# A change to a kernel

A Trainium2 kernel in Tile for eight cores. Each change is traced through the code before it is run; then its result is given, and at the end why.

## The inputs

From the reference program:

~~~python
kernel_name = 'mk_adj_resnorm_d4_adj_r2_7f3ae9'
~~~

The reference program's inputs, by name, type and shape, before any split over the cores:

~~~text
x: bfloat16 [8, 1500, 64]
adj: bfloat16 [8, 1500, 1500]
L0_gnn_kernel: bfloat16 [4, 64, 16]
L0_gnn_attention_kernel: bfloat16 [4, 64, 16]
L0_gnn_attention_kernel_2: bfloat16 [4, 64, 16]
L0_gnn_bias: bfloat16 [1, 1, 4, 16]
L2_gnn_weight: bfloat16 [64, 64]
L2_gnn_bias: bfloat16 [64]
~~~

## The kernel

This version passes the check below.

~~~python
import numpy as np
import concourse.bass as bass
import concourse.tile as tile
from concourse import mybir
from concourse.kernels.custom_comms.mesh import tile_mesh_allgather_device
F32 = mybir.dt.float32
BF16 = mybir.dt.bfloat16
F16 = mybir.dt.float16
ALU = mybir.AluOpType
ACT = mybir.ActivationFunctionType
AX = mybir.AxisListType
ET = mybir.EngineType
P = 125
T = 12
N = P * T
C = 3
TC = T // C
CW = P * TC
W = CW + 4
H = 4
D = 16
F = 64
BIG = 2048.0
EPS = 1e-5
GROUPS = [list(range(8))]
ACT_EVERY = 7
def input_shard_spec():
    m = ("core_a", "core_b", "hbm")
    return {"x": (m, None, None), "adj": (m, None, None)}
def kernel(tc, ins, outs):
    nc = tc.nc
    x_in, a_in, out = ins["x"], ins["adj"], outs[0]
    ident_np = np.zeros((P, 128), np.float32)
    ident_np[np.arange(P), np.arange(P)] = 1.0
    ident_d = nc.inline_tensor(ident_np, name="ident_c")
    with tc.sbuf_pool(name="const", bufs=1) as cp, tc.sbuf_pool(name="big", bufs=1) as bp:
        xb = cp.tile([P, T, F], BF16, name="xb")
        nc.sync.dma_start(out=xb[:].rearrange("p (c k) f -> p c k f", c=C), in_=x_in[0].rearrange("(c p k) f -> p c k f", c=C, k=TC))
        idf = cp.tile([P, 128], F32, name="idf")
        nc.gpsimd.dma_start(out=idf[:], in_=ident_d[:, :])
        kst = cp.tile([F, 3, H, D], BF16, name="kst")
        for i, nm in enumerate(("L0_gnn_attention_kernel", "L0_gnn_attention_kernel_2", "L0_gnn_kernel")):
            nc.scalar.dma_start(out=kst[:, i], in_=ins[nm].rearrange("h f d -> f h d"))
        an = []
        for t in range(T):
            a_t = bp.tile([P, N], BF16, name=f"an{t}")
            c, k = divmod(t, TC)
            nc.sync.dma_start(out=a_t[:], in_=a_in[0].rearrange("(c p k) j -> c k p j", c=C, k=TC)[c, k])
            an.append(a_t)
        bias0 = cp.tile([P, F], BF16, name="bias0")
        nc.sync.dma_start(out=bias0[:], in_=ins["L0_gnn_bias"].rearrange("a b h d -> (a b) (h d)").broadcast_to([P, F]))
        ww = cp.tile([128, F], BF16, name="ww")
        nc.sync.dma_start(out=ww[0:64], in_=ins["L2_gnn_weight"][:, :])
        nc.sync.dma_start(out=ww[64:128], in_=ins["L2_gnn_weight"][:, :])
        bias2 = cp.tile([P, F], BF16, name="bias2")
        nc.sync.dma_start(out=bias2[:], in_=ins["L2_gnn_bias"].rearrange("(a f) -> a f", a=1).broadcast_to([P, F]))
        kq = cp.tile([F, 2, H, 32], BF16, name="kq")
        nc.vector.memset(kq[:], 0.0)
        idb = cp.tile([P, 128], BF16, name="idb")
        nc.vector.tensor_copy(out=idb[:], in_=idf[:])
        id4 = cp.tile([P, 128], F16, name="id4")
        nc.vector.tensor_scalar(out=id4[:], in0=idf[:], scalar1=4.0, scalar2=None, op0=ALU.mult)
        nc.vector.tensor_copy(out=kq[:, :, :, 0:D], in_=kst[:, 0:2])
        epst = cp.tile([128, 1], F32, name="epst")
        nc.vector.memset(epst[:], EPS)
        mhalf = cp.tile([P, TC], F32, name="mhalf")
        nc.gpsimd.memset(mhalf[:], -0.5)
        fs = cp.tile([128, N + 4], F16, name="fs")
        fo = cp.tile([128, N + 4], F16, name="fo")
        ft = cp.tile([P, T, H, D + 1], F16, name="ft")
        xt = cp.tile([F, N], BF16, name="xt")
        nc.gpsimd.memset(fs[:, N:N + 4], 0.0)
        nc.gpsimd.memset(fo[:, N:N + 4], 0.0)
        nc.gpsimd.memset(ft[:, :, :, D:D + 1], 1.0)
        at, mt = [], []
        for c in range(C):
            a_c = bp.tile([P, T, W], BF16, name=f"at{c}")
            nc.gpsimd.memset(a_c[:, :, CW:W], 0.0)
            at.append(a_c)
            m_c = bp.tile([P, T, W], F16, name=f"mt{c}")
            nc.gpsimd.memset(m_c[:, :, CW:W], 0.0)
            mt.append(m_c)
        x0f = cp.tile([P, T, F], F32, name="x0f")
        x0h = cp.tile([P, T, F + 1], F16, name="x0h")
        nc.gpsimd.memset(x0h[:, :, F:F + 1], 1.0)
        dummy = cp.tile([P, 1], F32, name="dummy")
        def bc(ap, n):
            return ap.unsqueeze(2).to_broadcast([P, n, F])
        def layernorm(pool, y, n, o16, o32, tag, light=False):
            ve = nc.gpsimd if light else nc.vector
            s1 = pool.tile([P, n], F32, name="s1" + tag)
            nc.vector.reduce_sum(out=s1[:], in_=y, axis=AX.X)
            sq = pool.tile([P, n, F], F32, name="sq" + tag)
            if light:
                nc.gpsimd.tensor_tensor(out=sq[:], in0=y, in1=y, op=ALU.mult)
            else:
                nc.scalar.activation(out=sq[:], in_=y, func=ACT.Square)
            s2 = pool.tile([P, n], F32, name="s2" + tag)
            nc.vector.reduce_sum(out=s2[:], in_=sq[:], axis=AX.X)
            nm = pool.tile([P, n], F32, name="nm" + tag)
            ve.tensor_scalar(out=nm[:], in0=s1[:], scalar1=-1.0 / F, scalar2=0.0, op0=ALU.mult, op1=ALU.add)
            v = pool.tile([P, n], F32, name="v" + tag)
            ve.tensor_tensor(out=v[:], in0=s1[:], in1=nm[:], op=ALU.mult)
            ve.tensor_tensor(out=v[:], in0=v[:], in1=s2[:], op=ALU.add)
            rs = pool.tile([P, n], F32, name="rs" + tag)
            if light:
                nc.gpsimd.tensor_scalar(out=v[:], in0=v[:], scalar1=1.0 / F, scalar2=EPS, op0=ALU.mult, op1=ALU.add)
                nc.gpsimd.tensor_tensor(out=rs[:], in0=v[:], in1=mhalf[:, 0:n], op=ALU.pow)
            else:
                nc.scalar.activation(out=rs[:], in_=v[:], func=ACT.Sqrt, scale=1.0 / F, bias=epst[0:P])
                nc.vector.reciprocal(out=rs[:], in_=rs[:])
            yc = pool.tile([P, n, F], F32, name="yc" + tag)
            nc.gpsimd.tensor_tensor(out=yc[:], in0=y, in1=bc(nm[:], n), op=ALU.add)
            ve.tensor_tensor(out=o16, in0=yc[:], in1=bc(rs[:], n), op=ALU.mult)
            if o32 is not None:
                nc.gpsimd.tensor_tensor(out=o32, in0=yc[:], in1=bc(rs[:], n), op=ALU.mult)
        with tc.psum_pool(name="pm", bufs=1) as pm, tc.psum_pool(name="ps", bufs=6) as psp, \
                tc.sbuf_pool(name="wk", bufs=4) as wk, tc.sbuf_pool(name="we", bufs=8) as we, tc.sbuf_pool(name="lnp", bufs=2) as lnp:
            def flip(c, k, g, tp):
                t = c * TC + k
                for b in range(6):
                    cj, kj = divmod(6 * g + b, TC)
                    src = an[t][:].rearrange("i (c p k) -> i c k p", c=C, k=TC)[:, cj, kj, :]
                    nc.tensor.transpose(tp[:, b, 0:P], src, idb[:, 0:P])
            for g in range(3):
                tp = psp.tile([F, 4, 126], BF16, name="sc")
                for k in range(4):
                    nc.tensor.transpose(tp[:, k, 0:P], xb[:, 4 * g + k], idb[:, 0:P])
                nc.vector.tensor_copy(out=xt[:, g * CW:(g + 1) * CW].rearrange("f (k p) -> f k p", k=4), in_=tp[:, :, 0:P])
            for g in range(3):
                for i, dst in ((1, fo), (0, fs)):
                    pp = psp.tile([128, CW], F32, name="sc")
                    nc.tensor.matmul(pp[:], lhsT=kq[:, i].rearrange("f h d -> f (h d)"), rhs=xt[:, g * CW:(g + 1) * CW], start=True, stop=True)
                    nc.scalar.copy(out=dst[:, g * CW:(g + 1) * CW], in_=pp[:])
            for g in range(3):
                pp = psp.tile([P, 4, H, D], F32, name="sc")
                for k in range(4):
                    u = 4 * g + k
                    nc.tensor.matmul(pp[:, k].rearrange("p h d -> p (h d)"), lhsT=xt[:, u * P:(u + 1) * P], rhs=kst[:, 2].rearrange("f h d -> f (h d)"), start=True, stop=True)
                nc.vector.tensor_copy(out=ft[:, 4 * g:4 * g + 4, :, 0:D], in_=pp[:])
            for k in range(TC):
                for g in range(2):
                    tp = psp.tile([P, 6, 126], BF16, name="sc")
                    flip(0, k, g, tp)
                    us, ks = slice(6 * g, 6 * g + 6), slice(k * P, (k + 1) * P)
                    nc.scalar.copy(out=at[0][:, us, ks], in_=tp[:, :, 0:P])
                    nc.vector.tensor_scalar(out=mt[0][:, us, ks], in0=tp[:, :, 0:P], scalar1=BIG, scalar2=-BIG, op0=ALU.mult, op1=ALU.add)
            units = [(c, u, h) for c in range(C) for u in range(T) for h in range(H)]
            groups = [units[i:i + 3] for i in range(0, len(units), 3)]
            GPC = len(groups) // C
            sct, rt, et, accs = {}, {}, {}, {}
            def on_act(q):
                return q % ACT_EVERY == ACT_EVERY - 1
            def scores(gi):
                for un in groups[gi]:
                    c, u, h = un
                    sc = psp.tile([128, 512], F32, name="sc")
                    sct[un] = sc
                    nc.tensor.matmul(sc[:, 0:W], lhsT=fo[32 * h:32 * h + 32, u * P:u * P + 128], rhs=fs[32 * h:32 * h + 32, c * CW:c * CW + W], start=True, stop=False, skip_group_check=True)
            def lrelu(un, q):
                c, u, h = un
                sc = sct[un]
                if on_act(q):
                    r = wk.tile([P, W], F16, name="r")
                    nc.scalar.activation(out=r[:], in_=sc[0:P, 0:W], func=ACT.Relu)
                    rt[un] = r
                else:
                    r = wk.tile([P, W], F16, name="r")
                    nc.vector.scalar_tensor_tensor(out=r[:], in0=sc[0:P, 0:W], scalar=0.0, in1=mt[c][:, u, :], op0=ALU.max, op1=ALU.add)
                    rt[un] = r
            def expo(un, q):
                c, u, h = un
                sc = sct[un]
                nc.tensor.matmul(sc[:, 0:W], lhsT=id4[:], rhs=rt[un][:], start=False, stop=True, skip_group_check=True)
                e = we.tile([P, W], BF16, name="e")
                if on_act(q):
                    e0 = wk.tile([P, W], BF16, name="e0")
                    nc.scalar.activation(out=e0[:], in_=sc[0:P, 0:W], func=ACT.Exp, scale=0.05)
                    nc.gpsimd.tensor_tensor(out=e[:], in0=e0[:], in1=at[c][:, u, :], op=ALU.mult)
                else:
                    nc.scalar.activation(out=e[:], in_=sc[0:P, 0:W], func=ACT.Exp, scale=0.05)
                et[un] = e
            def attend(un):
                c, u, h = un
                if c not in accs:
                    accs[c] = pm.tile([128, TC, H, D + 1], F32, name="acc")
                for k in range(TC):
                    nc.tensor.matmul(accs[c][:, k, h, :], lhsT=et[un][:, k * P:k * P + 128], rhs=ft[:, u, h, :], start=(u == 0 and h == 0 and k == 0), stop=(u == T - 1), skip_group_check=True)
            misc = {}
            def flips(c, s):
                k, g, hf = s // 4, (s // 2) % 2, s % 2
                if hf == 0:
                    misc[0] = pm.tile([P, 6, 126], BF16, name="misc")
                tp = misc[0]
                t = c * TC + k
                for b in range(3 * hf, 3 * hf + 3):
                    cj, kj = divmod(6 * g + b, TC)
                    src = an[t][:].rearrange("i (c p k) -> i c k p", c=C, k=TC)[:, cj, kj, :]
                    nc.tensor.transpose(tp[:, b, 0:P], src, idb[:, 0:P])
                if hf == 1:
                    us, ks = slice(6 * g, 6 * g + 6), slice(k * P, (k + 1) * P)
                    nc.vector.tensor_copy(out=at[c][:, us, ks], in_=tp[:, :, 0:P])
                    nc.gpsimd.tensor_scalar(out=mt[c][:, us, ks], in0=at[c][:, us, ks], scalar1=BIG, scalar2=-BIG, op0=ALU.mult, op1=ALU.add)
            def finish(c):
                last = c == C - 1
                ve = nc.vector if last else nc.gpsimd
                a = lnp.tile([P, TC, H, D + 1], F32, name="a")
                nc.scalar.copy(out=a[:], in_=accs[c][0:P])
                if last:
                    nc.scalar.activation(out=dummy[:], in_=a[:, 0, 0, 0:1], func=ACT.Sqrt, scale=0.0, bias=epst[0:P])
                den = lnp.tile([P, TC, H], F32, name="den")
                dv = a[:, :, :, D:D + 1].rearrange("p k h o -> p k (h o)")
                ve.tensor_scalar(out=den[:], in0=dv, scalar1=0.0, scalar2=1.0, op0=ALU.is_equal, op1=ALU.mult)
                ve.tensor_tensor(out=den[:], in0=den[:], in1=dv, op=ALU.add)
                nc.vector.reciprocal(out=den[:], in_=den[:])
                y = lnp.tile([P, TC, H, D], F32, name="y0")
                ve.tensor_tensor(out=y[:], in0=a[:, :, :, 0:D], in1=den[:].unsqueeze(3).to_broadcast([P, TC, H, D]), op=ALU.mult)
                y3 = y[:].rearrange("p k h d -> p k (h d)")
                xs = slice(c * TC, (c + 1) * TC)
                ve.tensor_tensor(out=y3, in0=y3, in1=bias0[:].unsqueeze(1).to_broadcast([P, TC, F]), op=ALU.add)
                if last:
                    nc.vector.scalar_tensor_tensor(out=y3, in0=y3, scalar=0.0, in1=xb[:, xs, :], op0=ALU.max, op1=ALU.add)
                else:
                    nc.gpsimd.tensor_scalar(out=y3, in0=y3, scalar1=0.0, scalar2=1.0, op0=ALU.max, op1=ALU.mult)
                    nc.gpsimd.tensor_tensor(out=y3, in0=y3, in1=xb[:, xs, :], op=ALU.add)
                layernorm(lnp, y3, TC, x0h[:, xs, 0:F], x0f[:, xs, :], "a", light=not last)
            with tc.manual_schedule(engines={ET.PE}):
                scores(0)
                pend = []
                for gi, grp in enumerate(groups):
                    q0 = 3 * gi
                    c = grp[0][0]
                    lrelu(grp[0], q0)
                    if gi > 0:
                        expo(groups[gi - 1][2], q0 - 1)
                        attend(groups[gi - 1][0])
                    lrelu(grp[1], q0 + 1)
                    expo(grp[0], q0)
                    if gi > 0:
                        attend(groups[gi - 1][1])
                    if gi + 1 < len(groups):
                        scores(gi + 1)
                    lrelu(grp[2], q0 + 2)
                    expo(grp[1], q0 + 1)
                    if gi > 0:
                        attend(groups[gi - 1][2])
                        if gi % GPC == 0:
                            finish(c - 1)
                    if c + 1 < C:
                        flips(c + 1, gi % GPC)
                lastg = groups[-1]
                expo(lastg[2], 3 * len(groups) - 1)
                for un in lastg:
                    attend(un)
            finish(C - 1)
        with tc.psum_pool(name="pl", bufs=1) as pl, tc.sbuf_pool(name="l1", bufs=1) as lp:
            HT = T // 2
            def stat(t, u):
                k = t % TC
                return at[t // TC][:, u, k * P:k * P + 128]
            a1 = [pl.tile([128, HT, F + 1], F32, name=f"a1_{i}") for i in range(2)]
            for u in range(T):
                for t in range(T):
                    nc.tensor.matmul(a1[t // HT][:, t % HT, :], lhsT=stat(t, u), rhs=x0h[:, u, :], start=(u == 0 and t % HT == 0), stop=(u == T - 1), skip_group_check=True)
            x1f = lp.tile([P, T, F], F32, name="x1f")
            x1h = lp.tile([P, T, F], F16, name="x1h")
            xbb = lp.tile([P, T, F], F32, name="xbb")
            for i in range(2):
                sl = slice(i * HT, (i + 1) * HT)
                dn = lp.tile([P, HT], F32, name=f"dn{i}")
                dz = lp.tile([P, HT], F32, name=f"dz{i}")
                nc.vector.tensor_scalar(out=dn[:], in0=a1[i][0:P, :, F], scalar1=1.0, scalar2=None, op0=ALU.add)
                nc.vector.tensor_scalar(out=dz[:], in0=dn[:], scalar1=0.0, scalar2=1.2e-38, op0=ALU.is_equal, op1=ALU.mult)
                nc.vector.tensor_add(out=dn[:], in0=dn[:], in1=dz[:])
                nc.vector.reciprocal(out=dn[:], in_=dn[:])
                y = lp.tile([P, HT, F], F32, name=f"y1{i}")
                nc.vector.tensor_tensor(out=y[:], in0=a1[i][0:P, :, 0:F], in1=x0f[:, sl], op=ALU.add)
                nc.vector.tensor_tensor(out=y[:], in0=y[:], in1=bc(dn[:], HT), op=ALU.mult)
                nc.vector.tensor_tensor(out=y[:], in0=y[:], in1=x0f[:, sl], op=ALU.add)
                layernorm(lp, y[:], HT, x1h[:, sl], x1f[:, sl], f"b{i}")
                nc.gpsimd.tensor_tensor(out=xbb[:, sl], in0=x1f[:, sl], in1=bias2[:].unsqueeze(1).to_broadcast([P, HT, F]), op=ALU.add)
            agg = lp.tile([128, N + 4], F16, name="agg")
            nc.gpsimd.memset(agg[:, N:N + 4], 0.0)
            a2 = [pl.tile([128, CW], F32, name=f"a2_{c}") for c in range(C)]
            for u in range(T):
                q = 64 * (u % 2)
                for c in range(C):
                    nc.tensor.matmul(a2[c][q:q + 64, :], lhsT=x1h[:, u, :], rhs=at[c][:, u, 0:CW], start=(u < 2), stop=(u >= T - 2), skip_group_check=True)
            for c in range(C):
                if c == 1:
                    nc.vector.tensor_copy(out=agg[:, c * CW:(c + 1) * CW], in_=a2[c][:])
                else:
                    nc.scalar.copy(out=agg[:, c * CW:(c + 1) * CW], in_=a2[c][:])
            o2 = [pl.tile([128, HT, F], F32, name=f"a1_{i}") for i in range(2)]
            x2f = lp.tile([P, T, F], F32, name="x2f")
            x2h = lp.tile([P, T, F], F16, name="x2h")
            for t in range(T):
                nc.tensor.matmul(o2[t // HT][:, t % HT, :], lhsT=agg[:, t * P:t * P + 128], rhs=ww[:], start=True, stop=True, skip_group_check=True)
            for i in range(2):
                sl = slice(i * HT, (i + 1) * HT)
                y = lp.tile([P, HT, F], F32, name=f"y2{i}")
                nc.vector.tensor_tensor(out=y[:], in0=o2[i][0:P], in1=xbb[:, sl], op=ALU.add)
                layernorm(lp, y[:], HT, x2h[:, sl], x2f[:, sl], f"c{i}")
            a3 = [pl.tile([128, HT, F], F32, name=f"a3_{i}") for i in range(2)]
            for u in range(T):
                for t in range(T):
                    nc.tensor.matmul(a3[t // HT][:, t % HT, :], lhsT=stat(t, u), rhs=x2h[:, u, :], start=(u == 0 and t % HT == 0), stop=(u == T - 1), skip_group_check=True)
            mine = lp.tile([128, T, F], BF16, name="mine")
            nc.gpsimd.memset(mine[96:128], 0.0)
            for i in range(2):
                sl = slice(i * HT, (i + 1) * HT)
                y = lp.tile([P, HT, F], F32, name=f"y3{i}")
                nc.vector.scalar_tensor_tensor(out=y[:], in0=a3[i][0:P], scalar=0.5, in1=x2f[:, sl], op0=ALU.is_gt, op1=ALU.add)
                layernorm(lp, y[:], HT, mine[0:P, sl], None, f"d{i}")
            every = lp.tile([128, 8, T * F], BF16, name="every")
            tile_mesh_allgather_device(tc, every[:], mine[:].rearrange("p t f -> p (t f)"), "R p f -> S p R f", replica_groups=GROUPS)
            for b in range(8):
                eng = nc.sync if b % 2 == 0 else nc.scalar
                eng.dma_start(out=out[b].rearrange("(c p k) f -> p c (k f)", c=C, k=TC), in_=every[0:P, b, :].rearrange("p (c g) -> p c g", c=C))
~~~

## The check

Each version is built for the chip and then run in the instruction-level simulator with its race detector on. The run must end, and the outputs must be finite and agree with the reference within bounds. A version can fail by a data race, a semaphore race, a deadlock, NaN or inf, wrong values, a read of memory that it has not written, or a refusal by the build. The simulator fills memory that was never written with NaN and refuses most reads of bytes that still belong to an earlier tile. Tile gives a tile its slot at its first write; tiles of one tag take their slots in the order in which the code first writes them, while other ready work may be reordered; a deadlock over slots is found when the kernel is built.

## Change 1, to the kernel above

~~~diff
--- before.py
+++ after.py
@@ -10,13 +10,16 @@
 ACT = mybir.ActivationFunctionType
 AX = mybir.AxisListType
 ET = mybir.EngineType
-P = 125
+P = 128
 T = 12
-N = P * T
+N = 1500
+J0 = [min(P * t, N - P) for t in range(T)]
+DUP = P * T - N
 C = 3
 TC = T // C
-CW = P * TC
-W = CW + 4
+CO = [0, 512, 1024]
+CW = [512, 512, N - 1024]
+NP = 1536
 H = 4
 D = 16
 F = 64
@@ -24,29 +27,34 @@
 EPS = 1e-5
 GROUPS = [list(range(8))]
 ACT_EVERY = 7
+AHEAD = 4
+NX = 1488
 def input_shard_spec():
     m = ("core_a", "core_b", "hbm")
     return {"x": (m, None, None), "adj": (m, None, None)}
 def kernel(tc, ins, outs):
     nc = tc.nc
     x_in, a_in, out = ins["x"], ins["adj"], outs[0]
-    ident_np = np.zeros((P, 128), np.float32)
-    ident_np[np.arange(P), np.arange(P)] = 1.0
+    ident_np = np.eye(P, dtype=np.float32)
     ident_d = nc.inline_tensor(ident_np, name="ident_c")
     with tc.sbuf_pool(name="const", bufs=1) as cp, tc.sbuf_pool(name="big", bufs=1) as bp:
         xb = cp.tile([P, T, F], BF16, name="xb")
-        nc.sync.dma_start(out=xb[:].rearrange("p (c k) f -> p c k f", c=C), in_=x_in[0].rearrange("(c p k) f -> p c k f", c=C, k=TC))
-        idf = cp.tile([P, 128], F32, name="idf")
+        nc.scalar.dma_start(out=xb[:, 0:TC], in_=x_in[0][0:TC * P].rearrange("(t p) f -> p t f", p=P))
+        kst = cp.tile([F, 3, H, D], BF16, name="kst")
+        idf = cp.tile([P, P], F32, name="idf")
         nc.gpsimd.dma_start(out=idf[:], in_=ident_d[:, :])
-        kst = cp.tile([F, 3, H, D], BF16, name="kst")
         for i, nm in enumerate(("L0_gnn_attention_kernel", "L0_gnn_attention_kernel_2", "L0_gnn_kernel")):
             nc.scalar.dma_start(out=kst[:, i], in_=ins[nm].rearrange("h f d -> f h d"))
-        an = []
-        for t in range(T):
-            a_t = bp.tile([P, N], BF16, name=f"an{t}")
-            c, k = divmod(t, TC)
-            nc.sync.dma_start(out=a_t[:], in_=a_in[0].rearrange("(c p k) j -> c k p j", c=C, k=TC)[c, k])
-            an.append(a_t)
+        nc.scalar.dma_start(out=xb[:, TC:T - 1], in_=x_in[0][TC * P:(T - 1) * P].rearrange("(t p) f -> p t f", p=P))
+        nc.scalar.dma_start(out=xb[:, T - 1], in_=x_in[0][N - P:N])
+        at, mt = [], []
+        for u in range(T):
+            at.append(bp.tile([P, NP], BF16, name=f"at{u}"))
+            mt.append(bp.tile([P, N], F16, name=f"mt{u}"))
+            nc.sync.dma_start_transpose(out=at[u][:, 0:NX], in_=a_in[0][0:NX, J0[u]:J0[u] + P])
+        tl = cp.tile([P, T, 16], BF16, name="tl")
+        nc.sync.dma_start_transpose(out=tl[:, 0:T - 1, :], in_=a_in[0][N - 16:N, 0:(T - 1) * P])
+        nc.sync.dma_start_transpose(out=tl[:, T - 1, :], in_=a_in[0][N - 16:N, N - P:N])
         bias0 = cp.tile([P, F], BF16, name="bias0")
         nc.sync.dma_start(out=bias0[:], in_=ins["L0_gnn_bias"].rearrange("a b h d -> (a b) (h d)").broadcast_to([P, F]))
         ww = cp.tile([128, F], BF16, name="ww")
@@ -56,34 +64,26 @@
         nc.sync.dma_start(out=bias2[:], in_=ins["L2_gnn_bias"].rearrange("(a f) -> a f", a=1).broadcast_to([P, F]))
         kq = cp.tile([F, 2, H, 32], BF16, name="kq")
         nc.vector.memset(kq[:], 0.0)
-        idb = cp.tile([P, 128], BF16, name="idb")
+        fs = cp.tile([P, H, N], F16, name="fs")
+        fo = cp.tile([P, N], F16, name="fo")
+        ft = cp.tile([P, T, H, D + 1], F16, name="ft")
+        xt = cp.tile([F, N], BF16, name="xt")
+        nc.vector.memset(fs[:, :, 0:CW[0]], 0.0)
+        idb = cp.tile([P, P], BF16, name="idb")
         nc.vector.tensor_copy(out=idb[:], in_=idf[:])
-        id4 = cp.tile([P, 128], F16, name="id4")
+        id4 = cp.tile([P, P], F16, name="id4")
         nc.vector.tensor_scalar(out=id4[:], in0=idf[:], scalar1=4.0, scalar2=None, op0=ALU.mult)
         nc.vector.tensor_copy(out=kq[:, :, :, 0:D], in_=kst[:, 0:2])
-        epst = cp.tile([128, 1], F32, name="epst")
+        epst = cp.tile([P, 1], F32, name="epst")
         nc.vector.memset(epst[:], EPS)
         mhalf = cp.tile([P, TC], F32, name="mhalf")
         nc.gpsimd.memset(mhalf[:], -0.5)
-        fs = cp.tile([128, N + 4], F16, name="fs")
-        fo = cp.tile([128, N + 4], F16, name="fo")
-        ft = cp.tile([P, T, H, D + 1], F16, name="ft")
-        xt = cp.tile([F, N], BF16, name="xt")
-        nc.gpsimd.memset(fs[:, N:N + 4], 0.0)
-        nc.gpsimd.memset(fo[:, N:N + 4], 0.0)
         nc.gpsimd.memset(ft[:, :, :, D:D + 1], 1.0)
-        at, mt = [], []
-        for c in range(C):
-            a_c = bp.tile([P, T, W], BF16, name=f"at{c}")
-            nc.gpsimd.memset(a_c[:, :, CW:W], 0.0)
-            at.append(a_c)
-            m_c = bp.tile([P, T, W], F16, name=f"mt{c}")
-            nc.gpsimd.memset(m_c[:, :, CW:W], 0.0)
-            mt.append(m_c)
         x0f = cp.tile([P, T, F], F32, name="x0f")
         x0h = cp.tile([P, T, F + 1], F16, name="x0h")
-        nc.gpsimd.memset(x0h[:, :, F:F + 1], 1.0)
         dummy = cp.tile([P, 1], F32, name="dummy")
+        def undup(tile_ap):
+            nc.gpsimd.memset(tile_ap[0:DUP], 0.0)
         def bc(ap, n):
             return ap.unsqueeze(2).to_broadcast([P, n, F])
         def layernorm(pool, y, n, o16, o32, tag, light=False):
@@ -114,93 +114,81 @@
             ve.tensor_tensor(out=o16, in0=yc[:], in1=bc(rs[:], n), op=ALU.mult)
             if o32 is not None:
                 nc.gpsimd.tensor_tensor(out=o32, in0=yc[:], in1=bc(rs[:], n), op=ALU.mult)
-        with tc.psum_pool(name="pm", bufs=1) as pm, tc.psum_pool(name="ps", bufs=6) as psp, \
-                tc.sbuf_pool(name="wk", bufs=4) as wk, tc.sbuf_pool(name="we", bufs=8) as we, tc.sbuf_pool(name="lnp", bufs=2) as lnp:
-            def flip(c, k, g, tp):
-                t = c * TC + k
-                for b in range(6):
-                    cj, kj = divmod(6 * g + b, TC)
-                    src = an[t][:].rearrange("i (c p k) -> i c k p", c=C, k=TC)[:, cj, kj, :]
-                    nc.tensor.transpose(tp[:, b, 0:P], src, idb[:, 0:P])
-            for g in range(3):
-                tp = psp.tile([F, 4, 126], BF16, name="sc")
-                for k in range(4):
-                    nc.tensor.transpose(tp[:, k, 0:P], xb[:, 4 * g + k], idb[:, 0:P])
-                nc.vector.tensor_copy(out=xt[:, g * CW:(g + 1) * CW].rearrange("f (k p) -> f k p", k=4), in_=tp[:, :, 0:P])
-            for g in range(3):
-                for i, dst in ((1, fo), (0, fs)):
-                    pp = psp.tile([128, CW], F32, name="sc")
-                    nc.tensor.matmul(pp[:], lhsT=kq[:, i].rearrange("f h d -> f (h d)"), rhs=xt[:, g * CW:(g + 1) * CW], start=True, stop=True)
-                    nc.scalar.copy(out=dst[:, g * CW:(g + 1) * CW], in_=pp[:])
-            for g in range(3):
-                pp = psp.tile([P, 4, H, D], F32, name="sc")
-                for k in range(4):
-                    u = 4 * g + k
-                    nc.tensor.matmul(pp[:, k].rearrange("p h d -> p (h d)"), lhsT=xt[:, u * P:(u + 1) * P], rhs=kst[:, 2].rearrange("f h d -> f (h d)"), start=True, stop=True)
-                nc.vector.tensor_copy(out=ft[:, 4 * g:4 * g + 4, :, 0:D], in_=pp[:])
-            for k in range(TC):
-                for g in range(2):
-                    tp = psp.tile([P, 6, 126], BF16, name="sc")
-                    flip(0, k, g, tp)
-                    us, ks = slice(6 * g, 6 * g + 6), slice(k * P, (k + 1) * P)
-                    nc.scalar.copy(out=at[0][:, us, ks], in_=tp[:, :, 0:P])
-                    nc.vector.tensor_scalar(out=mt[0][:, us, ks], in0=tp[:, :, 0:P], scalar1=BIG, scalar2=-BIG, op0=ALU.mult, op1=ALU.add)
+        with tc.psum_pool(name="pm", bufs=1) as pm, tc.psum_pool(name="ps", bufs=7) as psp, \
+                tc.sbuf_pool(name="wk", bufs=5) as wk, tc.sbuf_pool(name="we", bufs=10) as we, tc.sbuf_pool(name="lnp", bufs=2) as lnp:
+            def xpose(c):
+                tp = psp.tile([F, TC, P], BF16, name="sc")
+                for k in range(TC):
+                    nc.tensor.transpose(tp[:, k, :], xb[:, TC * c + k], idb[:])
+                w = CW[c] // P * P
+                nc.vector.tensor_copy(out=xt[:, CO[c]:CO[c] + w], in_=tp[:].rearrange("f k p -> f (k p)")[:, 0:w])
+                if w < CW[c]:
+                    nc.vector.tensor_copy(out=xt[:, CO[c] + w:CO[c] + CW[c]], in_=tp[:, TC - 1, P - (CW[c] - w):P])
+            def project(c, i):
+                pp = psp.tile([P, 512], F32, name="sc")
+                cs = slice(CO[c], CO[c] + CW[c])
+                nc.tensor.matmul(pp[:, 0:CW[c]], lhsT=kq[:, i].rearrange("f h d -> f (h d)"), rhs=xt[:, cs], start=True, stop=True)
+                if i == 1:
+                    nc.scalar.copy(out=fo[:, cs], in_=pp[:, 0:CW[c]])
+                else:
+                    for h in range(H):
+                        hs = slice(32 * h, 32 * h + 32)
+                        if h % 2 == 0:
+                            nc.vector.tensor_copy(out=fs[hs, h, cs], in_=pp[hs, 0:CW[c]])
+                        else:
+                            nc.scalar.copy(out=fs[hs, h, cs], in_=pp[hs, 0:CW[c]])
+            def feats(c):
+                pp = psp.tile([P, TC, H, D], F32, name="sc")
+                for k in range(TC):
+                    u = TC * c + k
+                    nc.tensor.matmul(pp[:, k].rearrange("p h d -> p (h d)"), lhsT=xt[:, J0[u]:J0[u] + P], rhs=kst[:, 2].rearrange("f h d -> f (h d)"), start=True, stop=True)
+                nc.vector.tensor_copy(out=ft[:, TC * c:TC * c + TC, :, 0:D], in_=pp[:])
+                if c == C - 1:
+                    undup(ft[:, T - 1])
+            def masks(c, u):
+                cs = slice(CO[c], CO[c] + CW[c])
+                if c == C - 1:
+                    nc.gpsimd.tensor_copy(out=at[u][:, NX:N], in_=tl[:, u, 16 - (N - NX):16])
+                nc.gpsimd.tensor_scalar(out=mt[u][:, cs], in0=at[u][:, cs], scalar1=BIG, scalar2=-BIG, op0=ALU.mult, op1=ALU.add)
             units = [(c, u, h) for c in range(C) for u in range(T) for h in range(H)]
-            groups = [units[i:i + 3] for i in range(0, len(units), 3)]
-            GPC = len(groups) // C
+            NU = len(units)
+            UPC = NU // C
             sct, rt, et, accs = {}, {}, {}, {}
             def on_act(q):
                 return q % ACT_EVERY == ACT_EVERY - 1
-            def scores(gi):
-                for un in groups[gi]:
-                    c, u, h = un
-                    sc = psp.tile([128, 512], F32, name="sc")
-                    sct[un] = sc
-                    nc.tensor.matmul(sc[:, 0:W], lhsT=fo[32 * h:32 * h + 32, u * P:u * P + 128], rhs=fs[32 * h:32 * h + 32, c * CW:c * CW + W], start=True, stop=False, skip_group_check=True)
-            def lrelu(un, q):
-                c, u, h = un
-                sc = sct[un]
+            def score(q):
+                c, u, h = units[q]
+                sc = psp.tile([P, 512], F32, name="sc")
+                sct[q] = sc
+                nc.tensor.matmul(sc[:, 0:CW[c]], lhsT=fo[:, J0[u]:J0[u] + P], rhs=fs[:, h, CO[c]:CO[c] + CW[c]], start=True, stop=False, skip_group_check=True)
+            def lrelu(q):
+                c, u, h = units[q]
+                r = wk.tile([P, 512], F16, name="r")
+                rt[q] = r
                 if on_act(q):
-                    r = wk.tile([P, W], F16, name="r")
-                    nc.scalar.activation(out=r[:], in_=sc[0:P, 0:W], func=ACT.Relu)
-                    rt[un] = r
-                else:
-                    r = wk.tile([P, W], F16, name="r")
-                    nc.vector.scalar_tensor_tensor(out=r[:], in0=sc[0:P, 0:W], scalar=0.0, in1=mt[c][:, u, :], op0=ALU.max, op1=ALU.add)
-                    rt[un] = r
-            def expo(un, q):
-                c, u, h = un
-                sc = sct[un]
-                nc.tensor.matmul(sc[:, 0:W], lhsT=id4[:], rhs=rt[un][:], start=False, stop=True, skip_group_check=True)
-                e = we.tile([P, W], BF16, name="e")
+                    nc.scalar.activation(out=r[:, 0:CW[c]], in_=sct[q][:, 0:CW[c]], func=ACT.Relu)
+                else:
+                    nc.vector.scalar_tensor_tensor(out=r[:, 0:CW[c]], in0=sct[q][:, 0:CW[c]], scalar=0.0, in1=mt[u][:, CO[c]:CO[c] + CW[c]], op0=ALU.max, op1=ALU.add)
+            def expo(q):
+                c, u, h = units[q]
+                sc = sct[q]
+                w = CW[c]
+                nc.tensor.matmul(sc[:, 0:w], lhsT=id4[:], rhs=rt[q][:, 0:w], start=False, stop=True, skip_group_check=True)
+                e = we.tile([P, 512], BF16, name="e")
                 if on_act(q):
-                    e0 = wk.tile([P, W], BF16, name="e0")
-                    nc.scalar.activation(out=e0[:], in_=sc[0:P, 0:W], func=ACT.Exp, scale=0.05)
-                    nc.gpsimd.tensor_tensor(out=e[:], in0=e0[:], in1=at[c][:, u, :], op=ALU.mult)
-                else:
-                    nc.scalar.activation(out=e[:], in_=sc[0:P, 0:W], func=ACT.Exp, scale=0.05)
-                et[un] = e
-            def attend(un):
-                c, u, h = un
+                    e0 = wk.tile([P, 512], BF16, name="e0")
+                    nc.scalar.activation(out=e0[:, 0:w], in_=sc[:, 0:w], func=ACT.Exp, scale=0.05)
+                    nc.gpsimd.tensor_tensor(out=e[:, 0:w], in0=e0[:, 0:w], in1=at[u][:, CO[c]:CO[c] + w], op=ALU.mult)
+                else:
+                    nc.scalar.activation(out=e[:, 0:w], in_=sc[:, 0:w], func=ACT.Exp, scale=0.05)
+                et[q] = e
+            def attend(q):
+                c, u, h = units[q]
                 if c not in accs:
-                    accs[c] = pm.tile([128, TC, H, D + 1], F32, name="acc")
+                    accs[c] = pm.tile([P, TC, H, D + 1], F32, name="acc")
                 for k in range(TC):
-                    nc.tensor.matmul(accs[c][:, k, h, :], lhsT=et[un][:, k * P:k * P + 128], rhs=ft[:, u, h, :], start=(u == 0 and h == 0 and k == 0), stop=(u == T - 1), skip_group_check=True)
-            misc = {}
-            def flips(c, s):
-                k, g, hf = s // 4, (s // 2) % 2, s % 2
-                if hf == 0:
-                    misc[0] = pm.tile([P, 6, 126], BF16, name="misc")
-                tp = misc[0]
-                t = c * TC + k
-                for b in range(3 * hf, 3 * hf + 3):
-                    cj, kj = divmod(6 * g + b, TC)
-                    src = an[t][:].rearrange("i (c p k) -> i c k p", c=C, k=TC)[:, cj, kj, :]
-                    nc.tensor.transpose(tp[:, b, 0:P], src, idb[:, 0:P])
-                if hf == 1:
-                    us, ks = slice(6 * g, 6 * g + 6), slice(k * P, (k + 1) * P)
-                    nc.vector.tensor_copy(out=at[c][:, us, ks], in_=tp[:, :, 0:P])
-                    nc.gpsimd.tensor_scalar(out=mt[c][:, us, ks], in0=at[c][:, us, ks], scalar1=BIG, scalar2=-BIG, op0=ALU.mult, op1=ALU.add)
+                    o = J0[TC * c + k] - CO[c]
+                    nc.tensor.matmul(accs[c][:, k, h, :], lhsT=et[q][:, o:o + P], rhs=ft[:, u, h, :], start=(u == 0 and h == 0 and k == 0), stop=(u == T - 1), skip_group_check=True)
             def finish(c):
                 last = c == C - 1
                 ve = nc.vector if last else nc.gpsimd
@@ -224,40 +212,65 @@
                     nc.gpsimd.tensor_scalar(out=y3, in0=y3, scalar1=0.0, scalar2=1.0, op0=ALU.max, op1=ALU.mult)
                     nc.gpsimd.tensor_tensor(out=y3, in0=y3, in1=xb[:, xs, :], op=ALU.add)
                 layernorm(lnp, y3, TC, x0h[:, xs, 0:F], x0f[:, xs, :], "a", light=not last)
+                nc.gpsimd.memset(x0h[:, xs, F:F + 1], 1.0)
+                if last:
+                    undup(x0h[:, T - 1])
+            todo = {}
+            def at_step(q, f, *a):
+                todo.setdefault(q, []).append((f, a))
+            xpose(0)
+            project(0, 1)
+            project(0, 0)
+            for u in range(3):
+                masks(0, u)
+            at_step(0, feats, 0)
+            at_step(2, xpose, 1)
+            at_step(4, project, 1, 1)
+            at_step(6, feats, 1)
+            at_step(9, xpose, 2)
+            at_step(12, project, 2, 1)
+            at_step(15, feats, 2)
+            at_step(24, project, 1, 0)
+            at_step(60, project, 2, 0)
+            for c in range(C):
+                for u in range(T):
+                    if c or u >= 3:
+                        at_step(UPC * c + 4 * u - 13, masks, c, u)
+            attq, done = [], set()
             with tc.manual_schedule(engines={ET.PE}):
-                scores(0)
-                pend = []
-                for gi, grp in enumerate(groups):
-                    q0 = 3 * gi
-                    c = grp[0][0]
-                    lrelu(grp[0], q0)
-                    if gi > 0:
-                        expo(groups[gi - 1][2], q0 - 1)
-                        attend(groups[gi - 1][0])
-                    lrelu(grp[1], q0 + 1)
-                    expo(grp[0], q0)
-                    if gi > 0:
-                        attend(groups[gi - 1][1])
-                    if gi + 1 < len(groups):
-                        scores(gi + 1)
-                    lrelu(grp[2], q0 + 2)
-                    expo(grp[1], q0 + 1)
-                    if gi > 0:
-                        attend(groups[gi - 1][2])
-                        if gi % GPC == 0:
-                            finish(c - 1)
-                    if c + 1 < C:
-                        flips(c + 1, gi % GPC)
-                lastg = groups[-1]
-                expo(lastg[2], 3 * len(groups) - 1)
-                for un in lastg:
-                    attend(un)
+                for q in range(AHEAD):
+                    score(q)
+                for q in range(NU + 8):
+                    for f, a in todo.get(q, ()):
+                        f(*a)
+                    if q < NU:
+                        if q + AHEAD < NU:
+                            score(q + AHEAD)
+                        if q + 2 < NU and on_act(q + 2):
+                            lrelu(q + 2)
+                        if not on_act(q):
+                            lrelu(q)
+                        expo(q)
+                        attq.append((q + (5 if on_act(q) else 2), q))
+                    for d, qq in sorted(attq):
+                        if d <= q:
+                            attend(qq)
+                            attq.remove((d, qq))
+                            c = units[qq][0]
+                            if not any(units[z][0] == c for _, z in attq) and q >= UPC * (c + 1) + 1 and c not in done:
+                                done.add(c)
+                                if c < C - 1:
+                                    finish(c)
             finish(C - 1)
         with tc.psum_pool(name="pl", bufs=1) as pl, tc.sbuf_pool(name="l1", bufs=1) as lp:
             HT = T // 2
             def stat(t, u):
-                k = t % TC
-                return at[t // TC][:, u, k * P:k * P + 128]
+                return at[u][:, J0[t]:J0[t] + P]
+            def stat_fin(t, u):
+                c, k = divmod(t, TC)
+                return at[u][:, CO[c]:CO[c] + 4 * P].rearrange("j (p k) -> j k p", k=TC)[:, k, :]
+            for u in range(T):
+                nc.gpsimd.memset(at[u][:, N:NP], 0.0)
             a1 = [pl.tile([128, HT, F + 1], F32, name=f"a1_{i}") for i in range(2)]
             for u in range(T):
                 for t in range(T):
@@ -278,42 +291,51 @@
                 nc.vector.tensor_tensor(out=y[:], in0=y[:], in1=bc(dn[:], HT), op=ALU.mult)
                 nc.vector.tensor_tensor(out=y[:], in0=y[:], in1=x0f[:, sl], op=ALU.add)
                 layernorm(lp, y[:], HT, x1h[:, sl], x1f[:, sl], f"b{i}")
+                if i == 1:
+                    undup(x1h[:, T - 1])
                 nc.gpsimd.tensor_tensor(out=xbb[:, sl], in0=x1f[:, sl], in1=bias2[:].unsqueeze(1).to_broadcast([P, HT, F]), op=ALU.add)
-            agg = lp.tile([128, N + 4], F16, name="agg")
-            nc.gpsimd.memset(agg[:, N:N + 4], 0.0)
-            a2 = [pl.tile([128, CW], F32, name=f"a2_{c}") for c in range(C)]
+            agg = lp.tile([128, N], F16, name="agg")
+            a2 = [pl.tile([128, 512], F32, name=f"a2_{c}") for c in range(C)]
             for u in range(T):
                 q = 64 * (u % 2)
                 for c in range(C):
-                    nc.tensor.matmul(a2[c][q:q + 64, :], lhsT=x1h[:, u, :], rhs=at[c][:, u, 0:CW], start=(u < 2), stop=(u >= T - 2), skip_group_check=True)
+                    nc.tensor.matmul(a2[c][q:q + 64, 0:CW[c]], lhsT=x1h[:, u, :], rhs=at[u][:, CO[c]:CO[c] + CW[c]], start=(u < 2), stop=(u >= T - 2), skip_group_check=True)
             for c in range(C):
                 if c == 1:
-                    nc.vector.tensor_copy(out=agg[:, c * CW:(c + 1) * CW], in_=a2[c][:])
-                else:
-                    nc.scalar.copy(out=agg[:, c * CW:(c + 1) * CW], in_=a2[c][:])
+                    nc.vector.tensor_copy(out=agg[:, CO[c]:CO[c] + CW[c]], in_=a2[c][:, 0:CW[c]])
+                else:
+                    nc.scalar.copy(out=agg[:, CO[c]:CO[c] + CW[c]], in_=a2[c][:, 0:CW[c]])
             o2 = [pl.tile([128, HT, F], F32, name=f"a1_{i}") for i in range(2)]
-            x2f = lp.tile([P, T, F], F32, name="x2f")
+            x2s = lp.tile([P, T, F], F16, name="x2s")
+            nc.gpsimd.memset(x2s[96:128, 2 * TC:], 0.0)
             x2h = lp.tile([P, T, F], F16, name="x2h")
             for t in range(T):
-                nc.tensor.matmul(o2[t // HT][:, t % HT, :], lhsT=agg[:, t * P:t * P + 128], rhs=ww[:], start=True, stop=True, skip_group_check=True)
+                nc.tensor.matmul(o2[t // HT][:, t % HT, :], lhsT=agg[:, J0[t]:J0[t] + P], rhs=ww[:], start=True, stop=True, skip_group_check=True)
             for i in range(2):
                 sl = slice(i * HT, (i + 1) * HT)
                 y = lp.tile([P, HT, F], F32, name=f"y2{i}")
                 nc.vector.tensor_tensor(out=y[:], in0=o2[i][0:P], in1=xbb[:, sl], op=ALU.add)
-                layernorm(lp, y[:], HT, x2h[:, sl], x2f[:, sl], f"c{i}")
+                layernorm(lp, y[:], HT, x2h[:, sl], None, f"c{i}")
+                for t in range(i * HT, (i + 1) * HT):
+                    c, k = divmod(t, TC)
+                    lo = DUP if t == T - 1 else 0
+                    eng = nc.sync if t % 2 == 0 else nc.scalar
+                    eng.dma_start(out=x2s[32 * k:32 * k + (P - lo) // 4, TC * c:TC * c + TC, :], in_=x2h[lo:P, t, :])
+                if i == 1:
+                    undup(x2h[:, T - 1])
             a3 = [pl.tile([128, HT, F], F32, name=f"a3_{i}") for i in range(2)]
             for u in range(T):
                 for t in range(T):
-                    nc.tensor.matmul(a3[t // HT][:, t % HT, :], lhsT=stat(t, u), rhs=x2h[:, u, :], start=(u == 0 and t % HT == 0), stop=(u == T - 1), skip_group_check=True)
+                    nc.tensor.matmul(a3[t // HT][:, t % HT, :], lhsT=stat_fin(t, u), rhs=x2h[:, u, :], start=(u == 0 and t % HT == 0), stop=(u == T - 1), skip_group_check=True)
             mine = lp.tile([128, T, F], BF16, name="mine")
-            nc.gpsimd.memset(mine[96:128], 0.0)
             for i in range(2):
                 sl = slice(i * HT, (i + 1) * HT)
                 y = lp.tile([P, HT, F], F32, name=f"y3{i}")
-                nc.vector.scalar_tensor_tensor(out=y[:], in0=a3[i][0:P], scalar=0.5, in1=x2f[:, sl], op0=ALU.is_gt, op1=ALU.add)
+                nc.vector.scalar_tensor_tensor(out=y[:], in0=a3[i][0:P], scalar=0.5, in1=x2s[:, sl], op0=ALU.is_gt, op1=ALU.add)
                 layernorm(lp, y[:], HT, mine[0:P, sl], None, f"d{i}")
             every = lp.tile([128, 8, T * F], BF16, name="every")
             tile_mesh_allgather_device(tc, every[:], mine[:].rearrange("p t f -> p (t f)"), "R p f -> S p R f", replica_groups=GROUPS)
             for b in range(8):
                 eng = nc.sync if b % 2 == 0 else nc.scalar
-                eng.dma_start(out=out[b].rearrange("(c p k) f -> p c (k f)", c=C, k=TC), in_=every[0:P, b, :].rearrange("p (c g) -> p c g", c=C))
+                eng.dma_start(out=out[b][0:1024].rearrange("(c p k) f -> p c (k f)", c=2, k=TC), in_=every[:, b, 0:2 * TC * F].rearrange("p (c g) -> p c g", c=2))
+                eng.dma_start(out=out[b][1024:N].rearrange("(p k) f -> p (k f)", k=TC), in_=every[0:(N - 1024) // TC, b, 2 * TC * F:])
~~~

### Trace

1. Hunks in order.
 - Constants: `P` 125→128, `J0`, `DUP`=36, `CO`, `CW`=[512, 512, 476], `NP`, `NX`=1488. Row block 11 starts at 1372 and overlaps block 10 by 36 rows.
 - Loads: `xb` in three DMAs; `an` removed; `at[u]`, `mt[u]` per row block; `at` and `tl` filled by `dma_start_transpose`.
 - Constants block: `fs` is now [128, 4, 1500], with one partial memset; the memsets of `at`/`mt` pads and the `fs`/`fo` tails are gone.
 - Setup functions `xpose`, `project`, `feats`, `masks`; tag `sc` has 7 banks, `misc` is gone.
 - Loop: per-unit steps with `AHEAD`=4, a `todo` table, delayed `attend`.
 - `finish`: ones column and `undup` of `x0h`.
 - Later layers: `stat`, `stat_fin`, `a2` slices, `x2s` shuffle, `undup`, output DMAs.

2. Transposes. Input `a_in[0][0:NX, J0[u]:J0[u] + P]` is [1488, 128] and lands as [128, 1488]; 1488 = 93·16 and 128 = 8·16. The data is two-byte, the destination is SBUF, and all are issued from `nc.sync`, so one descriptor stream carries every transpose. `tl[:, T - 1, :]` starts 352 bytes into its row, which is 11·32. The Trainium skill's DMA page asks for HWDGE, SBUF destination, two-byte data, multiples of 16 and 32-byte alignment, and these numbers meet each (given aligned tile bases). How the builder maps the three-dimensional `tl[:, 0:T - 1, :]` is not printed, so no verdict rests on it.

3. PSUM. `acc` is 4·4·17·4 = 1088 bytes, one bank; seven `sc` banks make eight. `xpose` takes 4·128·2 = 1024 bytes per partition. The final scope has two `a1`, three `a2` and two `a3` tags, seven banks. The space closes on these counts.

4. Slots of `sc`. At step q a step places at most one setup tile, then `score(q + 4)`. The tile seven back from that score belongs to about q-3, or q-2 with a setup tile between. Its `expo` is in an earlier step, so the PE order has no cycle. Tag `e` has 10 slots against a longest delay of 5 steps. `r` has 5 and is taken at most two steps early. No deadlock is visible there.

5. Setup order of `fo`, `xt`, `ft`. `score` for u=4 is unit 16, issued at step 12; `project(1, 1)` is at step 4. u=8 is unit 32, issued at step 28; `project(2, 1)` is at step 12. `attend` of unit 16 falls at step 18 and `feats(1)` is at 6; `feats(2)` at 15 precedes unit 32. These hold.

6. Masks. Who writes `mt[u][:, 0:512]` before `lrelu` reads it? Before the loop, `for u in range(3): masks(0, u)` covers u=0, 1, 2. The others come from `at_step(UPC * c + 4 * u - 13, masks, c, u)` with `if c or u >= 3`. For c=0: u=4 gives 3, u=5 gives 7, u=11 gives 31. For u=3 the key is 0+12-13 = -1. The consumer is `for q in range(NU + 8): for f, a in todo.get(q, ())`, which starts at 0, so key -1 is never looked up. `masks(0, 3)` never runs.

7. Following it. Units 12 to 15 are (0, 3, h). 12 mod 7 = 5, so unit 12 takes the vector branch with `in1=mt[u][:, CO[c]:CO[c] + CW[c]]`, that is `mt[3][:, 0:512]`. The only later writers of `mt[3]` are `masks(1, 3)` at 48+12-13 = 47 and `masks(2, 3)` at 95, into other columns. At step 12 nothing in `mt[3]` has been written, and these columns never are. The read is of unwritten memory on every schedule. For c=1, u=0 the key is 35, ahead of unit 48, so only this block is missed.

8. `fs`. `score` now contracts over all 128 partitions: `rhs=fs[:, h, CO[c]:CO[c] + CW[c]]`. `project(c, 0)` writes only `fs[hs, h, cs]` with `hs` 32 partitions. The other 96 need zeros. The only memset is `nc.vector.memset(fs[:, :, 0:CW[0]], 0.0)`, columns 0 to 511. For c=1, `score(48)` at step 44 reads `fs[32:128, 0, 512:1024]`, which no line writes. c=2 does the same at columns 1024 to 1499. This is a second certain read of unwritten bytes.

9. Accumulator order. For c=1 unit 48 has 48 mod 7 = 6, so it is due at 53, while 49 and 50 are due at 51 and 52. `start=(u == 0 and h == 0 and k == 0)` sits on unit 48. The skill's PSUM page says `first_mm` clears the bits of the whole bank over the written quadrants, so the sums from units 49 and 50 would be overwritten at u=1. That would be a third fault, in chunk 1. c=0 begins with unit 0, due first; unit 96 has 96 mod 7 = 5 and is due first in chunk 2.

10. Finish. For c=0, unit 47 is due at 49 and `q >= UPC * (c + 1) + 1` is 49, so `finish(0)` comes before step 51's first new attend. The read of `acc` precedes its replacement.

11. Later layers. `at[u][:, N:NP]` is zeroed before `stat_fin` reads to 1536. `x2s[96:128, 2 * TC:]` is zeroed; block 11 writes (128-36)/4 = 23 partitions from 96, leaving rows 119 to 127 at zero. `undup` clears 36 rows from partition 0. These close.

12. Weighing. Steps 6, 7 and 8 are certain; step 9 is met later, in chunk 1. The earliest in program order is the vector read of `mt[3][:, 0:512]` at unit 12, followed by `fs` at unit 48. NaN would follow from either, but the unwritten read is its cause and comes first. The forecast is failure by a read of memory never written.

Verdict before the run: it reads memory that it has not written, or goes out of bounds (chance of passing: 2 in 100).

### Result

The version read memory that it had not written, or went out of bounds.

~~~text
concourse.bass_interp.WorkerFailure: Worker process crashed during simulation: 1 (exit code 1), 2 (exit code 1), 3 (exit code 1), 4 (exit code 1), 5 (exit code 1), 6 (exit code 1), 7 (exit code 1), 8 (exit code 1)
Worker 1 raised RuntimeError: Attempt to read data for sbuf tensor mt3_120 (id: 16) accessed memory that's uninitialized
(The other workers' errors are in this exception's `raised`, and on stderr.)
~~~

## Trying a fix

Steps 6 and 7 found this: `mt3_120` is `mt[3]`, whose columns 0 to 511 stay unwritten because key -1 is never looked up. The key needs a floor of 0. Steps 8 and 9 name two further faults, in `fs` and in `start`, mended here too.

~~~diff
--- before.py
+++ after.py
@@ -70,4 +70,5 @@
         xt = cp.tile([F, N], BF16, name="xt")
         nc.vector.memset(fs[:, :, 0:CW[0]], 0.0)
+        nc.gpsimd.memset(fs[:, :, CW[0]:N], 0.0)
         idb = cp.tile([P, P], BF16, name="idb")
         nc.vector.tensor_copy(out=idb[:], in_=idf[:])
@@ -185,9 +186,10 @@
             def attend(q):
                 c, u, h = units[q]
-                if c not in accs:
+                first = c not in accs
+                if first:
                     accs[c] = pm.tile([P, TC, H, D + 1], F32, name="acc")
                 for k in range(TC):
                     o = J0[TC * c + k] - CO[c]
-                    nc.tensor.matmul(accs[c][:, k, h, :], lhsT=et[q][:, o:o + P], rhs=ft[:, u, h, :], start=(u == 0 and h == 0 and k == 0), stop=(u == T - 1), skip_group_check=True)
+                    nc.tensor.matmul(accs[c][:, k, h, :], lhsT=et[q][:, o:o + P], rhs=ft[:, u, h, :], start=(first and k == 0), stop=(u == T - 1), skip_group_check=True)
             def finish(c):
                 last = c == C - 1
@@ -236,5 +238,5 @@
                 for u in range(T):
                     if c or u >= 3:
-                        at_step(UPC * c + 4 * u - 13, masks, c, u)
+                        at_step(max(0, UPC * c + 4 * u - 13), masks, c, u)
             attq, done = [], set()
             with tc.manual_schedule(engines={ET.PE}):
~~~

`masks(0, 3)` now runs at step 0, before unit 12. All of `fs` is zeroed before the four head slices are copied in, and `start` falls on the first matmul issued into each `acc`, unit 49 in chunk 1. No tile or slot is added. The remaining risk is the mapping of the transpose into `tl[:, 0:T - 1, :]` and the `x2s` shuffle, which the crash kept from being compared. A pass is more likely than not. Chance of passing: 77 in 100.

The patched version passed the check.

The run confirms that the three mended places suffice together; the `fs` and `start` hunks were not tested alone, and the patched version was not run on a chip. The patch cures the fault: `masks(0, 3)` now supplies the missing columns, at step 0, still inside the loop. It gives up no part of the change; it adds a Pool memset of `fs` columns 512 to 1499 before the setup projections.

## Why change 1 failed

The rule that decides the case, that every byte a vector instruction reads must have been written, is the check's. Before the change, the setup loops over `k` and `g` filled `mt[0]` ahead of `scores(0)`, all but its four pad columns, which a memset filled, so no first-chunk mask depended on a computed step. A chip would be harmed too (not run): the code leaves that mask as whatever the SBUF held.

The trace in hindsight. The forecast was right, by the real cause: steps 6 and 7.

Step 4 is false where it says the tile seven back from a score belongs to "about q-3, or q-2 with a setup tile between". With setup tiles at steps 0 and 2, the tile seven back from `score(7)` at step 3 is unit 2's, which is q-1. That unit's `expo` still belongs to an earlier step, so the conclusion stands.

The failing run stopped before the faults of steps 8 and 9 could show. Both follow from the code, and the patched version has neither; no run shows what either does by itself. Step 2 left open how the builder maps the `tl` transpose; the patched version passed with those lines unchanged.

To carry over. When setup work is moved into a table keyed by a computed loop step, evaluate the smallest and the largest key for each guard and confirm that the consuming loop reaches both, or that a direct call covers the work of any key it misses.
